# MoE stage of a Flamingo block: router matmul in plain fp32, normalised activations staged through `xT`, and the PSUM accumulator opened by matmul start flags instead of a memset

A Trainium2 kernel in raw Bass, reviewed for correctness before it was run.

## The reference

~~~python
import numpy as np
import jax
import jax.numpy as jnp
def _softmax(x, axis=-1):
    return jax.nn.softmax(x, axis=axis)
def _gelu(x):
    return jax.nn.gelu(x, approximate=True)
def _silu(x):
    return jax.nn.silu(x)
def _sigmoid(x):
    return jax.nn.sigmoid(x)
def _layernorm(x, axis=-1, eps=1e-05):
    m = jnp.mean(x, axis=axis, keepdims=True)
    v = jnp.var(x, axis=axis, keepdims=True)
    return (x - m) / jnp.sqrt(v + eps)
def _scatter_add(tgt, idx, src, axis=0):
    return tgt.at[idx].add(src)
def _segment_sum(src, seg, n):
    return jax.ops.segment_sum(src, seg, n)
kernel_name = 'mk_flamingo_gated_d1_seqx_r8_1472a2'
def setup_inputs(seed: int=0):
    np.random.seed(seed)
    _w = jnp.asarray
    def _rec_inputs():
        import jax
        import jax.numpy as jnp
        _rk = jax.random.key(seed)
        x = 7.22e-05 + 1 * jax.random.normal(jax.random.fold_in(_rk, 1), (4, 256, 256), jnp.float32)
        _lenS = 256 - jax.random.randint(jax.random.fold_in(_rk, 7), (4,), 0, max(1, 256 // 4) + 1, jnp.int32)
        _lenS2 = 1601 - jax.random.randint(jax.random.fold_in(_rk, 8), (4,), 0, max(1, 1601 // 4) + 1, jnp.int32)
        _ctx_2048P = jax.random.normal(jax.random.fold_in(_rk, 11), (4, 16, 256), jnp.float32)
        _ctx_2048c = jax.random.dirichlet(jax.random.fold_in(_rk, 511), 0.3 * jnp.ones((16,), jnp.float32), (4, 1601))
        _ctx_2048t = jnp.einsum('bsk,bkd->bsd', _ctx_2048c, _ctx_2048P)
        _ctx_2048t = _ctx_2048t * jax.lax.rsqrt(jnp.mean(jnp.square(_ctx_2048t)) + 1e-12) * 0.953939
        ctx_2048 = -0.000514642 + 1.00011 * (_ctx_2048t + 0.3 * jax.random.normal(jax.random.fold_in(_rk, 611), (4, 1601, 256), jnp.float32))
        _g = jax.random.normal(jax.random.fold_in(_rk, 9001), (2, 1), jnp.float32)
        _g = jnp.sign(_g) * jnp.maximum(jnp.abs(_g), 1.0) + (_g == 0) * 1.0
        g_xattn = _g[0]
        g_ffn = _g[1]
        return (x, ctx_2048, g_xattn, g_ffn)
    x, ctx_2048, g_xattn, g_ffn = _rec_inputs()
    def _L0_xattn_setup():
        import jax, jax.numpy as jnp
        import numpy as np
        D_MODEL = 256
        NUM_HEADS = 16
        HEAD_DIM = D_MODEL // NUM_HEADS
        def _fq_sym(x, axis):
            s = jnp.max(jnp.abs(x), axis=axis, keepdims=True) / 127.0
            s = jnp.maximum(s, 1e-08)
            q = jnp.clip(jnp.round(x / s), -127.0, 127.0) * s
            return x + jax.lax.stop_gradient(q - x)
        def _fq_unsigned(x, axis):
            s = jnp.max(x, axis=axis, keepdims=True) / 255.0
            s = jnp.maximum(s, 1e-08)
            q = jnp.clip(jnp.round(x / s), 0.0, 255.0) * s
            return x + jax.lax.stop_gradient(q - x)
        key = jax.random.key(seed)
        ks = jax.random.split(key, 8)
        B, N, M, C = (2, 256, 64, D_MODEL)
        return {'x': jax.random.normal(ks[0], (B, N, C), jnp.float32), 'cond': jax.random.normal(ks[1], (B, M, C), jnp.float32), 'Wq': jax.random.normal(ks[2], (C, C), jnp.float32) * 0.02, 'bq': jnp.zeros((C,), jnp.float32), 'Wkv': jax.random.normal(ks[3], (C, 2 * C), jnp.float32) * 0.02, 'bkv': jnp.zeros((2 * C,), jnp.float32), 'Wp': jax.random.normal(ks[4], (C, C), jnp.float32) * 0.02, 'bp': jnp.zeros((C,), jnp.float32)}
    _L0_xattn_all = _L0_xattn_setup()
    _L0_xattn_in = {k: v for k, v in _L0_xattn_all.items() if k in ('Wq', 'bq', 'Wkv', 'bkv', 'Wp', 'bp')}
    del _L0_xattn_all
    def _L0_ffn_setup():
        import jax, jax.numpy as jnp
        import numpy as np
        from jax import lax
        B, S, H = (1, 256, 256)
        E, I, TOP_K = (64, 64, 8)
        SHARED_I = 64
        key = jax.random.key(seed)
        ks = jax.random.split(key, 8)
        sc = 0.02
        return {'hidden_states': jax.random.normal(ks[0], (B, S, H), jnp.float32), 'router_w': jax.random.normal(ks[1], (E, H), jnp.float32) * sc, 'gate_up_proj': jax.random.normal(ks[2], (E, 2 * I, H), jnp.float32) * sc, 'down_proj': jax.random.normal(ks[3], (E, H, I), jnp.float32) * sc, 'shared_gate_w': jax.random.normal(ks[4], (SHARED_I, H), jnp.float32) * sc, 'shared_up_w': jax.random.normal(ks[5], (SHARED_I, H), jnp.float32) * sc, 'shared_down_w': jax.random.normal(ks[6], (H, SHARED_I), jnp.float32) * sc, 'shared_expert_gate_w': jax.random.normal(ks[7], (1, H), jnp.float32) * sc}
    _L0_ffn_all = _L0_ffn_setup()
    _L0_ffn_in = {k: v for k, v in _L0_ffn_all.items() if k in ('router_w', 'gate_up_proj', 'down_proj', 'shared_gate_w', 'shared_up_w', 'shared_down_w', 'shared_expert_gate_w')}
    del _L0_ffn_all
    return {'x': x, 'ctx_2048': ctx_2048, 'g_xattn': g_xattn, 'g_ffn': g_ffn, 'L0_xattn_Wq': _L0_xattn_in['Wq'], 'L0_xattn_bq': _L0_xattn_in['bq'], 'L0_xattn_Wkv': _L0_xattn_in['Wkv'], 'L0_xattn_bkv': _L0_xattn_in['bkv'], 'L0_xattn_Wp': _L0_xattn_in['Wp'], 'L0_xattn_bp': _L0_xattn_in['bp'], 'L0_ffn_router_w': _L0_ffn_in['router_w'], 'L0_ffn_gate_up_proj': _L0_ffn_in['gate_up_proj'], 'L0_ffn_down_proj': _L0_ffn_in['down_proj'], 'L0_ffn_shared_gate_w': _L0_ffn_in['shared_gate_w'], 'L0_ffn_shared_up_w': _L0_ffn_in['shared_up_w'], 'L0_ffn_shared_down_w': _L0_ffn_in['shared_down_w'], 'L0_ffn_shared_expert_gate_w': _L0_ffn_in['shared_expert_gate_w']}
def reference(x, ctx_2048, g_xattn, g_ffn, L0_xattn_Wq, L0_xattn_bq, L0_xattn_Wkv, L0_xattn_bkv, L0_xattn_Wp, L0_xattn_bp, L0_ffn_router_w, L0_ffn_gate_up_proj, L0_ffn_down_proj, L0_ffn_shared_gate_w, L0_ffn_shared_up_w, L0_ffn_shared_down_w, L0_ffn_shared_expert_gate_w):
    import jax
    import jax.numpy as jnp
    def _L0_xattn_ref(x, cond, Wq, bq, Wkv, bkv, Wp, bp):
        import jax, jax.numpy as jnp
        import numpy as np
        D_MODEL = 256
        NUM_HEADS = 16
        HEAD_DIM = D_MODEL // NUM_HEADS
        def _fq_sym(x, axis):
            s = jnp.max(jnp.abs(x), axis=axis, keepdims=True) / 127.0
            s = jnp.maximum(s, 1e-08)
            q = jnp.clip(jnp.round(x / s), -127.0, 127.0) * s
            return x + jax.lax.stop_gradient(q - x)
        def _fq_unsigned(x, axis):
            s = jnp.max(x, axis=axis, keepdims=True) / 255.0
            s = jnp.maximum(s, 1e-08)
            q = jnp.clip(jnp.round(x / s), 0.0, 255.0) * s
            return x + jax.lax.stop_gradient(q - x)
        B, N, C = x.shape
        H, hd = (NUM_HEADS, HEAD_DIM)
        q = (x @ Wq + bq).reshape(1, B * N, H, hd)
        kv = (cond @ Wkv + bkv).reshape(1, -1, 2, H, hd)
        k, v = (kv[:, :, 0], kv[:, :, 1])
        scale = 1.0 / np.sqrt(hd).astype(np.float32)
        q = jnp.transpose(q * scale, (0, 2, 1, 3))
        k = jnp.transpose(k, (0, 2, 1, 3))
        v = jnp.transpose(v, (0, 2, 1, 3))
        q = _fq_sym(q, axis=-1)
        k = _fq_sym(k, axis=-1)
        v = _fq_sym(v, axis=2)
        attn = jnp.einsum('bhqd,bhkd->bhqk', q, k)
        attn = jax.nn.softmax(attn.astype(jnp.float32), axis=-1)
        attn = _fq_unsigned(attn, axis=-1)
        out = jnp.einsum('bhqk,bhkd->bhqd', attn, v)
        out = jnp.transpose(out, (0, 2, 1, 3)).reshape(B, N, C)
        return out @ Wp + bp
    def _L0_ffn_ref(hidden_states, router_w, gate_up_proj, down_proj, shared_gate_w, shared_up_w, shared_down_w, shared_expert_gate_w):
        import jax, jax.numpy as jnp
        import numpy as np
        from jax import lax
        B, S, H = (1, 256, 256)
        E, I, TOP_K = (64, 64, 8)
        SHARED_I = 64
        b, s, h_dim = hidden_states.shape
        h = hidden_states.reshape(-1, h_dim)
        T = h.shape[0]
        shared = jnp.dot(jax.nn.silu(jnp.dot(h, shared_gate_w.T)) * jnp.dot(h, shared_up_w.T), shared_down_w.T)
        shared = jax.nn.sigmoid(jnp.dot(h, shared_expert_gate_w.T)) * shared
        logits = jnp.dot(h, router_w.T)
        probs = jax.nn.softmax(logits.astype(jnp.float32), axis=-1)
        top_vals, top_idx = lax.top_k(probs, TOP_K)
        top_vals = top_vals / jnp.sum(top_vals, axis=-1, keepdims=True)
        top_vals = top_vals.astype(h.dtype)
        comb = jnp.zeros((T, E), h.dtype).at[jnp.arange(T)[:, None], top_idx].add(top_vals)
        def body(acc, xs):
            wgu, wd, w_e = xs
            g, u = jnp.split(jnp.dot(h, wgu.T), 2, axis=-1)
            eo = jnp.dot(jax.nn.silu(g) * u, wd.T)
            return (acc + eo * w_e[:, None], None)
        expert_out, _ = lax.scan(body, jnp.zeros_like(h), (gate_up_proj, down_proj, comb.T))
        return (expert_out + shared).reshape(b, s, h_dim)
    x = x + jnp.tanh(g_xattn[0]) * _L0_xattn_ref(_layernorm(x, axis=-1), ctx_2048, L0_xattn_Wq, L0_xattn_bq, L0_xattn_Wkv, L0_xattn_bkv, L0_xattn_Wp, L0_xattn_bp)
    x = x + jnp.tanh(g_ffn[0]) * _L0_ffn_ref(_layernorm(x, axis=-1), L0_ffn_router_w, L0_ffn_gate_up_proj, L0_ffn_down_proj, L0_ffn_shared_gate_w, L0_ffn_shared_up_w, L0_ffn_shared_down_w, L0_ffn_shared_expert_gate_w)
    return x
_drawn_inputs = setup_inputs
def setup_inputs(seed=0):
    import zlib
    import numpy as np
    out = dict(_drawn_inputs(seed))
    spreads = {'L0_xattn_bq': (0.0, 0.8), 'L0_xattn_bkv': (0.0, 0.317), 'L0_xattn_bp': (0.0, 0.1)}
    factors = {'ctx_2048': 3.148,
     'L0_xattn_Wq': 8.0,
     'L0_xattn_Wkv': 3.095,
     'L0_ffn_router_w': 8.0,
     'L0_ffn_gate_up_proj': 8.0,
     'L0_ffn_down_proj': 8.0,
     'L0_ffn_shared_gate_w': 8.0,
     'L0_ffn_shared_up_w': 8.0,
     'L0_ffn_shared_down_w': 8.0,
     'L0_ffn_shared_expert_gate_w': 8.0}
    for name, (base, spread) in spreads.items():
        noise = np.random.default_rng([zlib.crc32(name.encode()), seed]).standard_normal(out[name].shape)
        drawn = base * np.exp(spread * noise) if base else spread * noise
        out[name] = jnp.asarray(drawn.astype(out[name].dtype))
    for name, factor in factors.items():
        out[name] = (out[name] * factor).astype(out[name].dtype)
    return out
~~~

## The kernel before

This version passed the check below.

Parts that the change does not touch are left out, as marked.

~~~python
from contextlib import ExitStack
import concourse.bass as bass
from concourse import mybir
F32 = mybir.dt.float32
F32R = mybir.dt.float32r
BF16 = mybir.dt.bfloat16
U8 = mybir.dt.uint8
U32 = mybir.dt.uint32
ALU = mybir.AluOpType
ACT = mybir.ActivationFunctionType
AX = mybir.AxisListType
P = 128
D = 256
KD = D // P
H = 16
HD = D // H
NQ = 1024
QT = NQ // P
NK = 6404
KC = 512
NKC = NK // KC
TAIL = NK - NKC * KC
TAILW = TAIL // 4
VT = 4 * (NKC + 1)
PARTS = 3
QR = PARTS * HD
HP = 64
SC = 1024
FIRST = (NK - KC) % SC
SCS = [(0, FIRST)] + [(a, SC) for a in range(FIRST, NK - KC, SC)] + [(NK - KC, KC)]
NSC = len(SCS)
UNITS = H * QT
STEPS = UNITS // 2
WG = 4
E = 64
I = 64
EG = 4
NEG = E // EG
TOPK = 8
RW = E + 2
ROUND = 1.5 * 2.0 ** 23
LN255 = 5.541263545158426
LN_EPS = 1e-5
QMIN = 1e-8
def last_axis(ap, n):
    return ap.unsqueeze(len(ap.shape)).broadcast_to(list(ap.shape) + [n])
def middle_axis(ap, n):
    return ap.unsqueeze(1).broadcast_to([ap.shape[0], n, ap.shape[1]])
def product(nc, out, stationary, moving, start, stop, **kw):
    (a_hi, a_lo), (b_hi, b_lo) = stationary, moving
    nc.tensor.matmul(out, a_hi, b_hi, start=start, stop=False, **kw)
    nc.tensor.matmul(out, a_hi, b_lo, start=False, stop=False, **kw)
    return nc.tensor.matmul(out, a_lo, b_hi, start=False, stop=stop, **kw)
class Steps:
    def __init__(self, engine, sem, base=0):
# ... lines 56 to 60 left out
LN_STEPS = 8
VAR_STEP = 3
# ... lines 63 to 85 left out
def projections(nc, io, keep, scratch):
    x, ident, sv, sq, v, kT, qT, heads_in = (keep[n] for n in ("x", "ident", "sv", "sq", "v", "kT", "qT", "heads_in"))
    kT_d, qT_d = scratch
    with ExitStack() as ctx:
        def sb(name, shape, dt=F32):
            return ctx.enter_context(nc.sbuf_tensor(name, shape, dt))
        def psum(name, shape, dt=F32):
            return ctx.enter_context(nc.psum_tensor(name, shape, dt))
        def sem(name):
            return ctx.enter_context(nc.semaphore(name))
        NC = NKC + 1
        ITEMS = NC + 2
        VP = 4 * KC
        VPS = [(a, min(VP, NK - a)) for a in range(0, NK, VP)]
# ... lines 100 to 167 left out
        LK = 5
        ctx_view = io["ctxT"].rearrange("(k p) n -> p k n", p=P)
        @block.sync
        def _(sp):
            def load(c, par, width):
                sp.dma_start(ctxc[:, par, :, 0:width],
                             ctx_view[:, :, bass.ds(c * KC, width)]).then_inc(ctx_in[par], 16)
            def store(n, par, dram, at, width):
                sp.wait_ge(turned_taken, n + 1)
                for half in range(2):
# ... lines 178 to 215 left out
        @block.gpsimd
        def _(pool):
            pool.memset(parts[:, :, :, :, :].rearrange("p a b h n -> p (a b h n)").bitcast(U32), 0).then_inc(consts, 1)
            pool.memset(v[:, :, VT - 4:VT, :], 0.0).then_inc(consts, 1)
            pool.memset(kT[:, :, :].rearrange("p a n -> p (a n)").bitcast(U32), 0).then_inc(consts, 1)
            pool.memset(qT[:, :, :].rearrange("p a n -> p (a n)").bitcast(U32), 0).then_inc(consts, 1)
            def residuals(c, par):
                pool.wait_ge(hi_done, c + 1)
                if not (isinstance(c, int) and c == 0):
                    pool.wait_ge(kparts, c)
                pool.tensor_tensor(kres[:, :, :].rearrange("p i (h e) -> p i h e", h=H),
                                   kq[:, par].rearrange("p i (h e) -> p i h e", h=H),
                                   parts[:, par, :, :, 0:HD], ALU.subtract).then_inc(res_done, 1)
                pool.wait_ge(mid_done, c + 1)
                pool.tensor_tensor(parts[:, par, :, :, 2 * HD:3 * HD],
                                   kres[:, :, :].rearrange("p i (h e) -> p i h e", h=H),
                                   parts[:, par, :, :, HD:2 * HD], ALU.subtract).then_inc(kparts, 1)
            residuals(0, 0)
            residuals(1, 1)
# ... lines 235 to 238 left out
            for n, (a, w) in enumerate(VPS):
                pool.wait_ge(v_shifted, n + 1)
                if n >= 2:
                    pool.wait_ge(v_turned, 4 * (n - 1))
                pool.tensor_scalar(vint[n % 2][:, 1, 0:w], vT[:, 1, a:a + w], -ROUND, 1.0,
                                   ALU.add, ALU.mult).then_inc(v_rounded2, 1)
        @block.scalar
        def _(act):
            act.wait_ge(qsteps, VAR_STEP)
            nc.scalar.activation(ln[:, 1, :], ln[:, 0, :], ACT.Sqrt).then_inc(root, 1)
            for k in range(KD):
                act.wait_ge(hT_turned, k + 1)
                nc.scalar.copy(hT[:, k, :], ptf[:, k * NQ:(k + 1) * NQ]).then_inc(hT_ready, 1)
            def chunk(c, par, width=KC):
                act.wait_ge(kq_ready, c + 1)
# ... lines 254 to 265 left out
            def evacuate_item(n, par, uses):
                act.wait_ge(turned_ready, n + 1)
                if not (isinstance(uses, int) and uses == 0):
                    act.wait_ge(stored[par], 32 * uses)
                nc.scalar.copy(turned[:, par, :, :], pt[:, :, :]).then_inc(turned_taken, 1)
            act.wait_ge(w_loaded, 48)
            act.wait_ge(consts, 2)
# ... lines 273 to 291 left out
        def _(pe):
            def project_k(c, par, width, loads):
# ... lines 294 to 296 left out
                for i in range(-(-width // P)):
                    m = min(P, width - i * P)
                    for k in range(KD):
                        mm = nc.tensor.matmul(pk[0:m, i, :], ctxc[:, par, k, i * P:i * P + m], wkv[:, k, 0:D],
                                              start=(k == 0), stop=(k == KD - 1))
                mm.then_inc(k_ready, 1)
            def project_v(c, par, width):
                if not (isinstance(c, int) and c == 0):
                    pe.wait_ge(v_taken, c)
                for n in range(KD):
                    for k in range(KD):
                        mm = nc.tensor.matmul(pv[:, n, 0:width], wkv[:, k, D + n * P:D + (n + 1) * P],
                                              ctxc[:, par, k, 0:width], start=(k == 0), stop=(k == KD - 1))
                mm.then_inc(v_ready, 1)
            def turn(n, par):
                if isinstance(n, int) and n == 0:
# ... lines 313 to 315 left out
                if isinstance(n, int) and n < 4:
                    pe.wait_ge(kparts if n < 2 else qparts, n % 2 + 1)
                else:
                    pe.wait_ge(kparts, n - 1)
                for i in range(4):
                    for g in range(H // 2):
                        mm = nc.tensor.transpose(
                            pt[:, g, i * P:(i + 1) * P],
                            parts[:, par, i, 2 * g:2 * g + 2, :].rearrange("p a b -> p (a b)"), identb[:, :])
                mm.then_inc(turned_ready, 1)
            pe.wait_ge(w_loaded, 48)
            project_k(0, 0, KC, 1)
            project_v(0, 0, KC)
            pe.wait_ge(h_ready, 1)
            for k in range(KD):
                for t in range(QT):
                    mm = nc.tensor.transpose(ptf[:, k * NQ + t * P:k * NQ + (t + 1) * P],
                                             h[:, t, k * P:(k + 1) * P], ident[:, :])
                mm.then_inc(hT_turned, 1)
            project_k(1, 1, KC, 1)
            pe.wait_ge(hT_ready, KD)
            pe.wait_ge(wq_loaded, 16)
            for t in range(QT):
                for k in range(KD):
                    mm = nc.tensor.matmul(ptf[:, t * D:(t + 1) * D], hT[:, k, t * P:(t + 1) * P], wq[:, k, :],
                                          start=(k == 0), stop=(k == KD - 1))
            mm.then_inc(q_ready, 1)
            project_v(1, 1, KC)
            turn(0, 0)
# ... lines 345 to 360 left out
            for t in range(NC):
# ... lines 362 to 368 left out
                for b in range(4):
                    for k in range(KD):
                        a = (t % 4) * 4 * P + b
                        mm = nc.tensor.transpose(pt[0:m, 2 * (t % 4) + b // 2, (b % 2) * D + k * P:][:, 0:P],
                                                 vint[n % 2][:, k, a:a + 4 * m - 3:4], identb[:, :])
                mm.then_inc(v_turned, 1)
        @block.vector
        def _(dve):
# ... lines 377 to 399 left out
            def v_maxima(c, width=KC):
                dve.wait_ge(v_taken, c + 1)
                nc.vector.tensor_reduce(vm[:, :, bass.ds(c, 1)].rearrange("p k o -> p (k o)"),
                                        vT[:, :, bass.ds(c * KC, width)], AX.X, ALU.max,
                                        apply_absolute_value=True).then_inc(v_max, 1)
            dve.wait_ge(w_loaded, 48)
            quantise(0, 0)
# ... lines 407 to 438 left out
            for n, (a, w) in enumerate(VPS):
# ... lines 440 to 446 left out
                nc.vector.tensor_scalar(vint[n % 2][:, 0, 0:w], vT[:, 0, a:a + w], ROUND, None,
                                        ALU.subtract).then_inc(v_rounded, 1)
def attention(nc, keep, scratch):
    ident, sq, o, sums, v, kT, qT, heads_in = (keep[n] for n in ("ident", "sq", "o", "sums", "v", "kT", "qT", "heads_in"))
    kT_d, qT_d = scratch
    LOOP = 8
    ORDER = [WG - 1] + list(range(WG - 1))
    LAG_T, LAG_PV = 2, 3
    with ExitStack() as ctx:
        def sb(name, shape, dt=F32):
            return ctx.enter_context(nc.sbuf_tensor(name, shape, dt))
        def psum(name, shape, dt=F32):
            return ctx.enter_context(nc.psum_tensor(name, shape, dt))
        def sem(name):
            return ctx.enter_context(nc.semaphore(name))
# ... lines 462 to 519 left out
        def _(pe):
            def scores(u, par, j, early, c):
# ... lines 522 to 527 left out
                for b in range(a, a + w, KC):
                    m = min(KC, a + w - b)
                    mm = nc.tensor.matmul(ps[:, buffer(j, c), b - a:b - a + m], qT[:, par, j * P:(j + 1) * P],
                                          kT[:, par, b:b + m], start=True, stop=True)
                mm.then_inc(scored, 1)
            def buffer(j, c):
                return (NSC * j + c) % 2
            def turn(w_, j, g, early):
# ... lines 536 to 544 left out
                for t in range(4 * g, min(4 * g + 4, NKC + 1)):
                    m = min(P, NK // 4 - t * P)
                    mm = nc.tensor.transpose(out[0:m, (t % 4) * P:(t % 4 + 1) * P], ew[:, t * P:t * P + m],
                                             ident[:, :])
                mm.then_inc(turned, 1)
            def weigh(w_, k, loads, n, early):
                par, j = k // 2, k % 2
# ... lines 552 to 561 left out
                if n == WG - 1:
                    mm.then_inc(weighed, 1)
            def unit(i, k, early=False):
                u, par, j = 4 * i + k, k // 2, k % 2
# ... lines 566 to 630 left out
        @block.gpsimd
        def _(pool):
            def unpack(w_, j, early):
                if not early:
                    pool.wait_ge(weighed, w_ - 1)
                for n, g in enumerate(ORDER):
                    pool.wait_ge(wordsd, WG * w_ + n + 1)
                    pool.sem_inc(pool_passed, 1)
                    m, a, b = (P, 4 * g, 4 * g + 4) if g < WG - 1 else (TAILW, NKC, NKC + 1)
# ... lines 640 to 649 left out
        def _(dve):
# ... lines 651 to 653 left out
            def maximum(u, j):
                dve.wait_ge(copied, NSC * (u + 1))
                nc.vector.tensor_reduce(nmax[:, j:j + 1], smax[:, j, :], AX.X, ALU.max, negate=True).then_inc(max_ready, 1)
            def make_bias(u, j):
                dve.wait_ge(max_ready, u + 1)
# ... lines 659 to 681 left out
def ffn(nc, io, keep):
    x, ident, sv, o, sums = keep["x"], keep["ident"], keep["sv"], keep["o"], keep["sums"]
    with ExitStack() as ctx:
        def sb(name, shape, dt=F32):
            return ctx.enter_context(nc.sbuf_tensor(name, shape, dt))
        def psum(name, shape, dt=F32):
            return ctx.enter_context(nc.psum_tensor(name, shape, dt))
        def sem(name):
            return ctx.enter_context(nc.semaphore(name))
# ... lines 691 to 693 left out
        gates = sb("gates", [P, 2])
        tgates = sb("tgates", [P, 2])
        rsum = sb("rsum", [P, UNITS])
        wps = sb("wps", [P, KD, D])
        on = sb("on", [P, QT, D])
        xT = sb("xT", [P, KD, NQ])
        hT_hi = sb("hT_hi", [P, KD, NQ], F32R)
        hT_lo = sb("hT_lo", [P, KD, NQ], F32R)
        y = sb("y", [P, QT, D])
        stats = sb("stats2", [P, QT, 6])
        mv = sb("mv2", [P, QT, 2])
        ln = sb("ln2", [P, 4, QT])
        router = sb("router", [P, KD, RW])
        router_hi = sb("router_hi", [P, KD, RW], F32R)
        router_lo = sb("router_lo", [P, KD, RW], F32R)
        lmax = sb("lmax", [P, QT])
        probs = sb("probs", [P, QT, E])
        psums = sb("psums", [P, QT])
        top = sb("top", [P, QT, TOPK])
        rest = sb("rest", [P, QT, E])
        sig = sb("sig", [P, QT])
        share = sb("share", [P, QT, E + 1])
        PIECE, WP = 2 * EG * I, KD + 1
        weights = sb("weights", [P, 2, WP, PIECE])
        weights_hi = sb("weights_hi", [P, 2, WP, PIECE], F32R)
        weights_lo = sb("weights_lo", [P, 2, WP, PIECE], F32R)
        th = sb("th", [P, 2, EG * I])
# ... lines 721 to 724 left out
        aT_lo = sb("aT_lo", [P, 2, 2 * P], F32R)
        pacc = psum("pacc", [P, QT, D])
        pgu = psum("pgu", [P, 2, 2 * EG * I])
        pat = psum("pat", [P, 2, KC])
        wide = pacc[:, :, :].rearrange("p t d -> p (t d)")
        loaded = sem("loaded3")
        tanhs = sem("tanhs")
        steps = sem("steps3")
        o_ready = sem("o_ready")
        turned = sem("turned3")
        xT_ready = sem("xT_ready")
        hT_high = sem("hT_high")
        hT_ready = sem("hT_ready3")
        root = sem("root3")
        proj = sem("proj")
        wp_ready = sem("wp_ready")
        h_ready = sem("h_ready3")
        routed = sem("routed")
        shifted = sem("shifted")
        exped = sem("exped3")
        share_ready = sem("share_ready")
        w_in = [sem("w_in0"), sem("w_in1")]
        w_hi = sem("w_hi")
        w_split = sem("w_split")
        router_split = sem("router_split")
        gu_ready = sem("gu_ready")
        th_ready = sem("th_ready")
        gl_ready = sem("gl_ready")
        gu_done = sem("gu_done")
        a_ready = sem("a_ready")
        a_turned = sem("a_turned")
        aT_high = sem("aT_high")
        aT_ready = sem("aT_ready")
        added = sem("added")
        xb_ready = sem("xb_ready")
        zeroed = sem("zeroed")
        y_ready = sem("y_ready")
        out_done = sem("out_done")
        block = ctx.enter_context(nc.Block())
        NU = (NEG + 1) * QT
        LAG_T, LAG_D = 2, 3
        HT = QT // 2
        LN_BASE = (2, 2 + LN_STEPS + 1)
        SPLIT_AT = (3, 4, 5)
        @block.sync
        def _(sp):
            for dst, src in ((wp[:, :, :], io["Wp"].rearrange("(k p) n -> p k n", p=P)),
                             (bp[:, :], io["bp"].broadcast_to([P, D])),
                             (gates[:, 0:1], io["g_xattn"].broadcast_to([P, 1])),
                             (gates[:, 1:2], io["g_ffn"].broadcast_to([P, 1])),
                             (router[:, :, :], io["router"].rearrange("(k p) n -> p k n", p=P))):
                sp.dma_start(dst, src).then_inc(loaded, 16)
            def load(g, par):
# ... lines 778 to 796 left out
            sp.wait_ge(out_done, 32)
        @block.tensor
        def _(pe):
            def turn_rows(half):
                for k in range(KD):
                    for t in range(HT):
                        mm = nc.tensor.transpose(wide[:, (2 * half + k) * KC + t * P:][:, 0:P],
                                                 on[:, HT * half + t, k * P:(k + 1) * P], ident[:, :])
                    mm.then_inc(turned, 1)
            for half in range(2):
                pe.wait_ge(o_ready, half + 1)
                turn_rows(half)
            pe.wait_ge(wp_ready, KD)
            for half in range(2):
                pe.wait_ge(xT_ready, KD * (half + 1))
                for t in range(HT * half, HT * (half + 1)):
                    for k in range(KD):
                        mm = nc.tensor.matmul(pacc[:, t, :], xT[:, k, t * P:(t + 1) * P], wps[:, k, :],
                                              start=(k == 0), stop=(k == KD - 1))
                mm.then_inc(proj, 1)
            for half in range(2):
                pe.wait_ge(h_ready, half + 1)
                turn_rows(half)
            pe.wait_ge(router_split, 2)
            for half in range(2):
                pe.wait_ge(hT_ready, KD * (half + 1))
                for t in range(HT):
                    for k in range(KD):
                        at = (HT * half + t) * P
                        mm = product(nc, pat[:, half, t * P:t * P + RW], [h[:, k, at:at + P] for h in (hT_hi, hT_lo)],
                                     [r[:, k, :] for r in (router_hi, router_lo)], start=(k == 0), stop=(k == KD - 1))
            mm.then_inc(routed, 1)
            def gate_up(n, g, g_par, t, early, width=2 * EG * I):
                if t == 0:
                    pe.wait_ge(w_split, WP * g + KD)
                if not (early and n < 2):
                    pe.wait_ge(gu_done, n - 1)
                for k in range(KD):
                    mm = product(nc, pgu[:, t % 2, 0:width], [h[:, k, t * P:(t + 1) * P] for h in (hT_hi, hT_lo)],
                                 [w[:, g_par, k, 0:width] for w in (weights_hi, weights_lo)],
                                 start=(k == 0), stop=(k == KD - 1))
                mm.then_inc(gu_ready, 1)
            def turn(n, b, early, width=EG * I):
                pe.wait_ge(a_ready, n + 1)
                if not (early and n < 2):
                    pe.wait_ge(aT_ready, n - 1)
                for k in range(-(-width // P)):
                    m = min(P, width - k * P)
                    mm = nc.tensor.transpose(pat[0:m, b, k * P:(k + 1) * P], act_in[:, b, k * P:k * P + m], ident[:, :])
                mm.then_inc(a_turned, 1)
            def add(n, b, g, t, g_par, early, width=EG * I):
                if t == 0:
                    pe.wait_ge(w_split, WP * (g + 1))
                if early and n == 0:
                    pe.wait_ge(zeroed, 1)
                pe.wait_ge(aT_ready, n + 1)
                for k in range(-(-width // P)):
                    m = min(P, width - k * P)
                    mm = product(nc, pacc[:, t, :], [a[0:m, b, k * P:(k + 1) * P] for a in (aT_hi, aT_lo)],
                                 [w[0:m, g_par, KD, k * D:(k + 1) * D] for w in (weights_hi, weights_lo)],
                                 start=False, stop=False, skip_group_check=True)
                mm.then_inc(added, 1)
            def group(base, g, g_par, early, last=False):
                for t in range(QT):
                    n = base + t
                    gate_up(n, g, g_par, t, early, 2 * I if last else 2 * EG * I)
                    if not (early and n < LAG_T):
                        turn(n - LAG_T, t % 2, early, I if last and t >= LAG_T else EG * I)
                    if not (early and n < LAG_D):
                        same = t >= LAG_D
                        add(n - LAG_D, (t - LAG_D) % 2, g if same else g - 1, (t - LAG_D) % QT,
                            g_par if same else 1 - g_par, early, I if last and same else EG * I)
            group(0, 0, 0, True)
            group(QT, 1, 1, False)
            with pe.Fori(1, NEG // 2) as i:
                for par in range(2):
                    group(2 * QT * i + QT * par, 2 * i + par, par, False)
            group(NEG * QT, NEG, 0, False, last=True)
            for t in range(LAG_D):
                n = NU + t
# ... lines 877 to 880 left out
        def _(act):
# ... lines 882 to 885 left out
            def split_weights(g, par, piece):
                if piece == 0:
                    act.wait_ge(w_in[par], 32 * (g // 2 + 1))
                    if not (isinstance(g, int) and g < 2):
                        act.wait_ge(gu_ready, QT * (g - 1))
                if piece == KD and not (isinstance(g, int) and g < 2):
                    act.wait_ge(added, QT * (g - 1))
                nc.scalar.copy(weights_hi[:, par, piece, :], weights[:, par, piece, :]).then_inc(w_hi, 1)
            for half in range(2):
                cols = slice(half * KC, (half + 1) * KC)
                for k in range(KD):
                    act.wait_ge(turned, KD * half + k + 1)
                    nc.scalar.copy(xT[:, k, cols], wide[:, (2 * half + k) * KC:][:, 0:KC]).then_inc(xT_ready, 1)
            nc.scalar.copy(router_hi[:, :, :], router[:, :, :]).then_inc(router_split, 1)
            for g in range(2):
                for piece in range(WP):
                    split_weights(g, g, piece)
            for half in range(2):
                act.wait_ge(steps, LN_BASE[half] + VAR_STEP)
                ts = slice(HT * half, HT * (half + 1))
                nc.scalar.activation(ln[:, 1, ts], ln[:, 0, ts], ACT.Sqrt).then_inc(root, 1)
            for half in range(2):
                cols = slice(half * KC, (half + 1) * KC)
                for k in range(KD):
                    act.wait_ge(turned, KD * (2 + half) + k + 1)
                    nc.scalar.copy(hT_hi[:, k, cols], wide[:, (2 * half + k) * KC:][:, 0:KC]).then_inc(hT_high, 1)
            act.wait_ge(shifted, 1)
            nc.scalar.activation(probs[:, :, :], probs[:, :, :], ACT.Exp).then_inc(exped, 1)
            nc.scalar.activation(sig[:, :], sig[:, :], ACT.Tanh, scale=0.5).then_inc(exped, 1)
            def tanh(n, b, early, width=EG * I):
                act.wait_ge(gu_ready, n + 1)
                if not (early and n < 2):
                    act.wait_ge(gl_ready, n - 1)
                nc.scalar.activation(th[:, b, 0:width], pgu[:, b, 0:width], ACT.Tanh, scale=0.5).then_inc(th_ready, 1)
            def take(n, b, early, width=EG * I):
                act.wait_ge(a_turned, n + 1)
                if not (early and n < 2):
                    act.wait_ge(added, n - 1)
                m, w = (P, width) if width > P else (width, P)
                nc.scalar.copy(aT_hi[0:m, b, 0:w], pat[0:m, b, 0:w]).then_inc(aT_high, 1)
            def unit(n, g, par, t):
                tanh(n, t % 2, False)
                take(n - 2, t % 2, False)
                if t in SPLIT_AT:
                    split_weights(g + 1, 1 - par, SPLIT_AT.index(t))
            tanh(0, 0, True)
            tanh(1, 1, True)
            for n in range(2, 4):
                tanh(n, n % 2, False)
# ... lines 935 to 949 left out
        def _(pool):
            def weigh(n, b, t, col, early, experts=EG):
                pool.wait_ge(gu_done, n + 1)
                if not (early and n < 2):
                    pool.wait_ge(a_turned, n - 1)
                w = experts * I
                nc.gpsimd.tensor_tensor(act_in[:, b, 0:w].rearrange("p (e i) -> p e i", e=experts),
                                        gu[:, b, 0:w].rearrange("p (e i) -> p e i", e=experts),
                                        last_axis(share[:, t, bass.ds(col, experts)], I), ALU.mult).then_inc(a_ready, 1)
            def rest_of(par, piece, g):
                pool.wait_ge(w_hi, WP * g + piece + 1)
                nc.gpsimd.tensor_tensor(weights_lo[:, par, piece, :], weights[:, par, piece, :],
                                        weights_hi[:, par, piece, :].bitcast(F32), ALU.subtract).then_inc(w_split, 1)
            def group(g, par, early=False):
                for t in range(QT):
                    weigh(QT * g + t, t % 2, t, EG * g, early)
                    if t in SPLIT_AT and not early:
                        rest_of(1 - par, SPLIT_AT.index(t), g + 1)
            pool.wait_ge(loaded, 16 * 5)
            pool.wait_ge(tanhs, 1)
            nc.gpsimd.tensor_scalar(bpg[:, :], bp[:, :], tgates[:, 0:1], 0.0, ALU.mult, ALU.add).then_inc(xb_ready, 1)
            pool.wait_ge(xb_ready, 1)
            for half in range(2):
                ts = slice(HT * half, HT * (half + 1))
                nc.gpsimd.tensor_tensor(y[:, ts, :], x[:, ts, :], middle_axis(bpg[:, :], HT), ALU.add).then_inc(xb_ready, 1)
            for g in range(2):
                for piece in range(WP):
                    rest_of(g, piece, g)
            pool.wait_ge(share_ready, 1)
            group(0, 0, True)
            group(1, 1)
            with pool.Fori(1, NEG // 2) as i:
                for par in range(2):
                    group(2 * i + par, par)
            for t in range(QT):
                weigh(NEG * QT + t, t % 2, t, E, False, 1)
        @block.vector
        def _(dve):
            c = Steps(dve, steps)
            c.then(nc.vector.reciprocal(rsum[:, :], sums[:, :]))
            rs = rsum[:, :].rearrange("p (g h j) -> p g j h", h=H, j=2)
            ov = o[:, :].rearrange("p (g h j d) -> p g j h d", h=H, j=2, d=HD)
            for t in range(QT):
                done = nc.vector.tensor_tensor(on[:, t, :].rearrange("p (h d) -> p h d", h=H), ov[:, t // 2, t % 2],
                                               last_axis(rs[:, t // 2, t % 2], HD), ALU.mult)
                if t % HT == HT - 1:
                    done.then_inc(o_ready, 1)
            dve.wait_ge(xb_ready, 3)
            for half in range(2):
                tiles = range(HT * half, HT * (half + 1))
                ts = slice(HT * half, HT * (half + 1))
                dve.wait_ge(proj, half + 1)
                c.then(nc.vector.scalar_tensor_tensor(x[:, ts, :], pacc[:, ts, :], tgates[:, 0:1], y[:, ts, :],
                                                      ALU.mult, ALU.add))
                assert c.n == LN_BASE[half]
                layernorm(nc, dve, c, x, stats, mv, ln, on, root, h_ready, tiles, half + 1)
            dve.wait_ge(router_split, 1)
            nc.vector.tensor_tensor(router_lo[:, :, :], router[:, :, :], router_hi[:, :, :].bitcast(F32),
                                    ALU.subtract).then_inc(router_split, 1)
            for half in range(2):
                cols = slice(half * KC, (half + 1) * KC)
                for k in range(KD):
                    dve.wait_ge(hT_high, KD * half + k + 1)
                    nc.vector.tensor_tensor(hT_lo[:, k, cols], wide[:, (2 * half + k) * KC:][:, 0:KC],
                                            hT_hi[:, k, cols].bitcast(F32), ALU.subtract).then_inc(hT_ready, 1)
            dve.wait_ge(routed, 1)
            logits = pat[:, :, :].rearrange("p b (t n) -> p (b t) n", n=P)
            c.then(nc.vector.tensor_reduce(lmax[:, :], logits[:, :, 0:E], AX.X, ALU.max))
            nc.vector.tensor_copy(sig[:, :], logits[:, :, E])
            nc.vector.tensor_tensor(probs[:, :, :], logits[:, :, 0:E], last_axis(lmax[:, :], E),
                                    ALU.subtract).then_inc(shifted, 1)
            dve.wait_ge(exped, 2)
            c.then(nc.vector.tensor_reduce(psums[:, :], probs[:, :, :], AX.X, ALU.add))
            c.then(nc.vector.reciprocal(psums[:, :], psums[:, :]))
            c.then(nc.vector.tensor_tensor(probs[:, :, :], probs[:, :, :], last_axis(psums[:, :], E), ALU.mult))
            for t in range(QT):
                done = nc.vector.max(top[:, t, :], probs[:, t, :])
            c.then(done)
            for t in range(QT):
                done = nc.vector.match_replace(rest[:, t, :], top[:, t, :], probs[:, t, :], -1.0)
            c.then(done)
            c.then(nc.vector.tensor_reduce(lmax[:, :], top[:, :, :], AX.X, ALU.add))
            c.then(nc.vector.reciprocal(lmax[:, :], lmax[:, :]))
            c.then(nc.vector.tensor_scalar(lmax[:, :], lmax[:, :], 0.5, None, ALU.mult))
            c.then(nc.vector.scalar_tensor_tensor(probs[:, :, :], rest[:, :, :], 0.0, probs[:, :, :], ALU.is_lt, ALU.mult))
            nc.vector.tensor_tensor(share[:, :, 0:E], probs[:, :, :], last_axis(lmax[:, :], E), ALU.mult)
            nc.vector.tensor_scalar(share[:, :, E], sig[:, :], 1.0, 0.25, ALU.add, ALU.mult).then_inc(share_ready, 1)
            nc.vector.memset(pacc[:, :, :], 0.0).then_inc(zeroed, 1)
            def times(n, b, early, width=EG * I):
                dve.wait_ge(th_ready, n + 1)
                if not (early and n < 1):
                    dve.wait_ge(gu_done, n)
                nc.vector.scalar_tensor_tensor(gl[:, b, 0:width], th[:, b, 0:width], 1.0, pgu[:, b, 0:width],
                                               ALU.add, ALU.mult).then_inc(gl_ready, 1)
                dve.wait_ge(gl_ready, n + 1)
                if not (early and n < 2):
                    dve.wait_ge(a_ready, n - 1)
                nc.vector.tensor_tensor(gu[:, b, 0:width], gl[:, b, 0:width], pgu[:, b, width:2 * width],
                                        ALU.mult).then_inc(gu_done, 1)
            def rest_of(n, b, early, width=EG * I):
                dve.wait_ge(aT_high, n + 1)
                if not (early and n < 2):
                    dve.wait_ge(added, n - 1)
                m, w = (P, width) if width > P else (width, P)
                nc.vector.tensor_tensor(aT_lo[0:m, b, 0:w], pat[0:m, b, 0:w], aT_hi[0:m, b, 0:w].bitcast(F32),
                                        ALU.subtract).then_inc(aT_ready, 1)
            for n in range(4):
                times(n, n % 2, n < 2)
                if n >= 2:
                    rest_of(n - 2, n % 2, True)
            with dve.Fori(2, NEG * QT // 2) as i:
                for b in range(2):
# ... lines 1062 to 1072 left out
def program(nc, io):
    with ExitStack() as ctx:
        def sb(name, shape, dt=F32):
            return ctx.enter_context(nc.sbuf_tensor(name, shape, dt))
        keep = {
# ... lines 1078 to 1084 left out
            "heads_in": [ctx.enter_context(nc.semaphore(f"heads_in{j}")) for j in range(2)],
# ... lines 1086 to 1088 left out
        scratch = (nc.dram_tensor("kT_parts", (H, QR, NK), BF16, kind="Internal").ap(),
                   nc.dram_tensor("qT_parts", (H, QR, NQ), BF16, kind="Internal").ap())
# ... lines 1091 to 1093 left out
def kernel(**inputs):
    import numpy as np
    import concourse.bacc as bacc
    from concourse.bass_utils import run_bass_kernel_spmd
    g = {k: np.asarray(a) for k, a in inputs.items()}
    gu = g["L0_ffn_gate_up_proj"].reshape(NEG, EG, 2, I, D)
    arrays = {
        "x": g["x"].reshape(NQ, D),
        "ctxT": g["ctx_2048"].reshape(NK, D).T,
        "eye": np.eye(P, dtype=np.float32),
        "Wq": g["L0_xattn_Wq"], "bq": g["L0_xattn_bq"].reshape(1, D),
        "Wkv": g["L0_xattn_Wkv"], "bkv": g["L0_xattn_bkv"].reshape(1, 2 * D),
        "bv": g["L0_xattn_bkv"][D:].reshape(KD, P).T,
        "Wp": g["L0_xattn_Wp"], "bp": g["L0_xattn_bp"].reshape(1, D),
        "g_xattn": g["g_xattn"].reshape(1, 1), "g_ffn": g["g_ffn"].reshape(1, 1),
        "router": np.concatenate([g["L0_ffn_router_w"], g["L0_ffn_shared_expert_gate_w"],
                                  g["L0_ffn_shared_expert_gate_w"]], 0).T,
        "gate_up": gu.transpose(0, 4, 2, 1, 3).reshape(NEG, D, 2 * EG * I),
        "down": g["L0_ffn_down_proj"].transpose(0, 2, 1).reshape(NEG, EG * I, D),
        "shared_gate_up": np.concatenate([g["L0_ffn_shared_gate_w"], g["L0_ffn_shared_up_w"]], 0).T,
        "shared_down": g["L0_ffn_shared_down_w"].T,
    }
    nc = bacc.Bacc("TRN2", target_bir_lowering=False, num_devices=1)
    io, feed = {}, {}
    for name, a in arrays.items():
        feed[f"in_{name}"] = np.ascontiguousarray(a)
        io[name] = nc.dram_tensor(f"in_{name}", a.shape, mybir.dt.from_np(a.dtype), kind="ExternalInput").ap()
    io["out"] = nc.dram_tensor("out_x", (NQ, D), F32, kind="ExternalOutput").ap()
    program(nc, io)
# ... lines 1123 to 1125 left out
~~~

## The change

The change shortens the path from the second layernorm to the expert loop. ScalarE copies the transposed activations out of PSUM into `xT`, which the output projection no longer needs, so the router runs as one fp32 matmul on `xT` and `router` with no hi/lo split. `hT_hi` and `hT_lo` are then built from `xT` in SBUF by ScalarE and GpSimd while the routing proceeds. The zeroing of `pacc` on VectorE goes away: the first expert matmul of each token tile starts its accumulation with `start=True`.

~~~diff
--- before.py
+++ after.py
@@ -36,9 +36,8 @@
 I = 64
 EG = 4
 NEG = E // EG
 TOPK = 8
-RW = E + 2
 ROUND = 1.5 * 2.0 ** 23
 LN255 = 5.541263545158426
 LN_EPS = 1e-5
 QMIN = 1e-8
@@ -702,11 +701,9 @@
         y = sb("y", [P, QT, D])
         stats = sb("stats2", [P, QT, 6])
         mv = sb("mv2", [P, QT, 2])
         ln = sb("ln2", [P, 4, QT])
-        router = sb("router", [P, KD, RW])
-        router_hi = sb("router_hi", [P, KD, RW], F32R)
-        router_lo = sb("router_lo", [P, KD, RW], F32R)
+        router = sb("router", [P, KD, E + 1])
         lmax = sb("lmax", [P, QT])
         probs = sb("probs", [P, QT, E])
         psums = sb("psums", [P, QT])
         top = sb("top", [P, QT, TOPK])
@@ -745,9 +742,8 @@
         share_ready = sem("share_ready")
         w_in = [sem("w_in0"), sem("w_in1")]
         w_hi = sem("w_hi")
         w_split = sem("w_split")
-        router_split = sem("router_split")
         gu_ready = sem("gu_ready")
         th_ready = sem("th_ready")
         gl_ready = sem("gl_ready")
         gu_done = sem("gu_done")
@@ -756,9 +752,8 @@
         aT_high = sem("aT_high")
         aT_ready = sem("aT_ready")
         added = sem("added")
         xb_ready = sem("xb_ready")
-        zeroed = sem("zeroed")
         y_ready = sem("y_ready")
         out_done = sem("out_done")
         block = ctx.enter_context(nc.Block())
         NU = (NEG + 1) * QT
@@ -816,20 +811,21 @@
                 mm.then_inc(proj, 1)
             for half in range(2):
                 pe.wait_ge(h_ready, half + 1)
                 turn_rows(half)
-            pe.wait_ge(router_split, 2)
-            for half in range(2):
-                pe.wait_ge(hT_ready, KD * (half + 1))
+            for half in range(2):
+                pe.wait_ge(xT_ready, KD * (2 + half + 1))
                 for t in range(HT):
                     for k in range(KD):
                         at = (HT * half + t) * P
-                        mm = product(nc, pat[:, half, t * P:t * P + RW], [h[:, k, at:at + P] for h in (hT_hi, hT_lo)],
-                                     [r[:, k, :] for r in (router_hi, router_lo)], start=(k == 0), stop=(k == KD - 1))
+                        mm = nc.tensor.matmul(pat[:, half, t * P:t * P + E + 1], xT[:, k, at:at + P], router[:, k, :],
+                                              start=(k == 0), stop=(k == KD - 1))
             mm.then_inc(routed, 1)
             def gate_up(n, g, g_par, t, early, width=2 * EG * I):
                 if t == 0:
                     pe.wait_ge(w_split, WP * g + KD)
+                if early and n in (0, HT):
+                    pe.wait_ge(hT_ready, KD * (n // HT + 1))
                 if not (early and n < 2):
                     pe.wait_ge(gu_done, n - 1)
                 for k in range(KD):
                     mm = product(nc, pgu[:, t % 2, 0:width], [h[:, k, t * P:(t + 1) * P] for h in (hT_hi, hT_lo)],
@@ -846,16 +842,14 @@
                 mm.then_inc(a_turned, 1)
             def add(n, b, g, t, g_par, early, width=EG * I):
                 if t == 0:
                     pe.wait_ge(w_split, WP * (g + 1))
-                if early and n == 0:
-                    pe.wait_ge(zeroed, 1)
                 pe.wait_ge(aT_ready, n + 1)
                 for k in range(-(-width // P)):
                     m = min(P, width - k * P)
                     mm = product(nc, pacc[:, t, :], [a[0:m, b, k * P:(k + 1) * P] for a in (aT_hi, aT_lo)],
                                  [w[0:m, g_par, KD, k * D:(k + 1) * D] for w in (weights_hi, weights_lo)],
-                                 start=False, stop=False, skip_group_check=True)
+                                 start=(n < QT and k == 0) if early else False, stop=False, skip_group_check=True)
                 mm.then_inc(added, 1)
             def group(base, g, g_par, early, last=False):
                 for t in range(QT):
                     n = base + t
@@ -895,9 +889,8 @@
                 cols = slice(half * KC, (half + 1) * KC)
                 for k in range(KD):
                     act.wait_ge(turned, KD * half + k + 1)
                     nc.scalar.copy(xT[:, k, cols], wide[:, (2 * half + k) * KC:][:, 0:KC]).then_inc(xT_ready, 1)
-            nc.scalar.copy(router_hi[:, :, :], router[:, :, :]).then_inc(router_split, 1)
             for g in range(2):
                 for piece in range(WP):
                     split_weights(g, g, piece)
             for half in range(2):
@@ -907,9 +900,14 @@
             for half in range(2):
                 cols = slice(half * KC, (half + 1) * KC)
                 for k in range(KD):
                     act.wait_ge(turned, KD * (2 + half) + k + 1)
-                    nc.scalar.copy(hT_hi[:, k, cols], wide[:, (2 * half + k) * KC:][:, 0:KC]).then_inc(hT_high, 1)
+                    nc.scalar.copy(xT[:, k, cols], wide[:, (2 * half + k) * KC:][:, 0:KC]).then_inc(xT_ready, 1)
+            for half in range(2):
+                cols = slice(half * KC, (half + 1) * KC)
+                for k in range(KD):
+                    act.wait_ge(xT_ready, KD * (2 + half) + k + 1)
+                    nc.scalar.copy(hT_hi[:, k, cols], xT[:, k, cols]).then_inc(hT_high, 1)
             act.wait_ge(shifted, 1)
             nc.scalar.activation(probs[:, :, :], probs[:, :, :], ACT.Exp).then_inc(exped, 1)
             nc.scalar.activation(sig[:, :], sig[:, :], ACT.Tanh, scale=0.5).then_inc(exped, 1)
             def tanh(n, b, early, width=EG * I):
@@ -974,8 +972,14 @@
                 nc.gpsimd.tensor_tensor(y[:, ts, :], x[:, ts, :], middle_axis(bpg[:, :], HT), ALU.add).then_inc(xb_ready, 1)
             for g in range(2):
                 for piece in range(WP):
                     rest_of(g, piece, g)
+            for half in range(2):
+                cols = slice(half * KC, (half + 1) * KC)
+                for k in range(KD):
+                    pool.wait_ge(hT_high, KD * half + k + 1)
+                    nc.gpsimd.tensor_tensor(hT_lo[:, k, cols], xT[:, k, cols], hT_hi[:, k, cols].bitcast(F32),
+                                            ALU.subtract).then_inc(hT_ready, 1)
             pool.wait_ge(share_ready, 1)
             group(0, 0, True)
             group(1, 1)
             with pool.Fori(1, NEG // 2) as i:
@@ -1002,17 +1006,8 @@
                 c.then(nc.vector.scalar_tensor_tensor(x[:, ts, :], pacc[:, ts, :], tgates[:, 0:1], y[:, ts, :],
                                                       ALU.mult, ALU.add))
                 assert c.n == LN_BASE[half]
                 layernorm(nc, dve, c, x, stats, mv, ln, on, root, h_ready, tiles, half + 1)
-            dve.wait_ge(router_split, 1)
-            nc.vector.tensor_tensor(router_lo[:, :, :], router[:, :, :], router_hi[:, :, :].bitcast(F32),
-                                    ALU.subtract).then_inc(router_split, 1)
-            for half in range(2):
-                cols = slice(half * KC, (half + 1) * KC)
-                for k in range(KD):
-                    dve.wait_ge(hT_high, KD * half + k + 1)
-                    nc.vector.tensor_tensor(hT_lo[:, k, cols], wide[:, (2 * half + k) * KC:][:, 0:KC],
-                                            hT_hi[:, k, cols].bitcast(F32), ALU.subtract).then_inc(hT_ready, 1)
             dve.wait_ge(routed, 1)
             logits = pat[:, :, :].rearrange("p b (t n) -> p (b t) n", n=P)
             c.then(nc.vector.tensor_reduce(lmax[:, :], logits[:, :, 0:E], AX.X, ALU.max))
             nc.vector.tensor_copy(sig[:, :], logits[:, :, E])
@@ -1033,9 +1028,8 @@
             c.then(nc.vector.tensor_scalar(lmax[:, :], lmax[:, :], 0.5, None, ALU.mult))
             c.then(nc.vector.scalar_tensor_tensor(probs[:, :, :], rest[:, :, :], 0.0, probs[:, :, :], ALU.is_lt, ALU.mult))
             nc.vector.tensor_tensor(share[:, :, 0:E], probs[:, :, :], last_axis(lmax[:, :], E), ALU.mult)
             nc.vector.tensor_scalar(share[:, :, E], sig[:, :], 1.0, 0.25, ALU.add, ALU.mult).then_inc(share_ready, 1)
-            nc.vector.memset(pacc[:, :, :], 0.0).then_inc(zeroed, 1)
             def times(n, b, early, width=EG * I):
                 dve.wait_ge(th_ready, n + 1)
                 if not (early and n < 1):
                     dve.wait_ge(gu_done, n)
@@ -1105,10 +1099,9 @@
         "Wkv": g["L0_xattn_Wkv"], "bkv": g["L0_xattn_bkv"].reshape(1, 2 * D),
         "bv": g["L0_xattn_bkv"][D:].reshape(KD, P).T,
         "Wp": g["L0_xattn_Wp"], "bp": g["L0_xattn_bp"].reshape(1, D),
         "g_xattn": g["g_xattn"].reshape(1, 1), "g_ffn": g["g_ffn"].reshape(1, 1),
-        "router": np.concatenate([g["L0_ffn_router_w"], g["L0_ffn_shared_expert_gate_w"],
-                                  g["L0_ffn_shared_expert_gate_w"]], 0).T,
+        "router": np.concatenate([g["L0_ffn_router_w"], g["L0_ffn_shared_expert_gate_w"]], 0).T,
         "gate_up": gu.transpose(0, 4, 2, 1, 3).reshape(NEG, D, 2 * EG * I),
         "down": g["L0_ffn_down_proj"].transpose(0, 2, 1).reshape(NEG, EG * I, D),
         "shared_gate_up": np.concatenate([g["L0_ffn_shared_gate_w"], g["L0_ffn_shared_up_w"]], 0).T,
         "shared_down": g["L0_ffn_shared_down_w"].T,
~~~

## The check

The check is the build for the chip, then a run in the instruction-level simulator with its race detector on. The run must end, and the outputs must be finite and agree with the reference within bounds. The ways it can end:

A. it passes
B. a data race: two accesses to the same memory (SBUF, PSUM or DRAM) that nothing orders, a PSUM bank conflict among them
C. a semaphore race: a wait that different increments can meet, or an increment or clear that is not ordered with a wait and can change what the wait sees
D. deadlock or hang: instructions wait on each other for ever, whether the build finds the cycle, the simulator stops, or the run times out
E. NaN or inf turns up in an output or on the way
F. wrong values: finite, but they differ from the reference by more than the check allows
G. a read of memory that was never written or still holds another tile's data, or an access out of bounds
H. the build refuses the kernel: no space, an operand or instruction that the hardware rules do not allow, or a check of the builder such as low-precision accumulation
I. the chip stops the program with an error

## The review, before the run

**Reuse of `xT`: safe.** The projection matmuls read `xT`, and ScalarE later overwrites it with normalised rows. That write waits for `turned` at 5 to 8. Those transposes wait for `h_ready`, which follows `proj` for the same half. Column ranges match by half.

**`xT_ready`: safe.** ScalarE makes 4 increments in the first pass and 4 in the second. PE waits for 2 and 4, then `KD * (2 + half + 1)` = 6 and 8. ScalarE's own waits before the `hT_hi` copies are 5 to 8.

**`hT_high` and `hT_ready`: safe.** There are four increments each. GpSimd waits for 1 to 4. `gate_up` waits for 2 at n = 0 and 4 at n = HT = 4, before the matching columns are read. GpSimd finishes six `rest_of` calls first; those depend only on the early weight splits, so no cycle appears.

**Router: safe on the visible lines.** Width is E + 1 = 65 in the tile, the host array and the PSUM slice. Plain fp32 operands are already used with `wps`. PE no longer waits on `router_split`. Its `wp_ready` and `xT_ready` waits follow ScalarE, which must already have waited for the router load in order to copy it before. DVE reads of `pat` still precede PE's next write through `share_ready` and `a_ready`.

**Removal of `zeroed`: ordering is safe.** All ScalarE reads of `wide` finish before PE passes `xT_ready` 8, and DVE no longer reads `wide`. No race or bank conflict on `pacc` follows.

**Accumulator state in `pacc`: the least trusted place.** `pacc` is `[P, QT, D]` fp32. One tile is 1 KiB, so tiles (0,1), (2,3), (4,5) and (6,7) each share a 2 KiB bank. The Trainium skill's "PSUM — Partial Sum Buffer" page says a starting matmul clears the written bits of the whole bank in the quadrants it writes. It also says a later non-starting matmul overwrites where the bit is clear.

The new flag is `start=(n < QT and k == 0) if early else False`.
- n = 0 starts tile 0 and finishes its group-0 sum.
- n = 1 starts tile 1 in the same bank and clears tile 0's bits, leaving the data.
- n = 8 (group 1, tile 0) issues its first product with `start=False`, finds the bits clear and overwrites.

Tile 0 therefore loses experts 0 to 3. Tile 2 loses them the same way through n = 3. The old code avoided this because, with `start=False` on every add, no start cleared a neighbour's bits; its memset made the first add safe, since overwriting and adding onto zero give the same. The projection into the same `pacc` is not hurt, because each tile's sum finishes before its neighbour starts and is never resumed.

**The flag also misses three tiles.** `group(0, 0, 0, True)` issues adds only for n = 0 to 4, since LAG_D = 3. Adds 5, 6 and 7 come from `group(QT, 1, 1, False)` with `early` false, so they never start.
- Tile 5 is saved by tile 4's start in the same bank.
- Bank 3 (tiles 6 and 7) gets no start at all. It last held `turn_rows(1)` output, fp32 transposes that set bits.
- If each transpose starts its own group, the bits of the last one survive: columns 384 to 511, the second half of tile 7. Normalised activations are added there. If transposes do not clear, both tiles are polluted.

**Size of the error.** A token picks 8 of 64 experts, so about 40% of rows in tiles 0 and 2 would lose an expert if choices were even. The weights are scaled by 8, and |tanh(g)| is at least 0.76. Stale values in tile 7 are of order 1. Both are far above rounding, and all stay finite. `skip_group_check=True` silences the group check. A simulator that cleared bits only per element would still leave tiles 5 to 7 adding onto stale data.

**Numerics otherwise:** the fp32 router is no less precise than the split one.

A 2%, B 2%, C 1%, D 1%, E 1%, F 91%, G 1%, H 1%

Forecast: F

## The result

The version gave wrong values.

~~~text
output 0 (4, 256, 256): relative error 9.937e-02 (under 2e-2 is asked for); farthest at (1, 53, 43): 0.8199370503425598 for 23.398578643798828
~~~

## The repair

A later version passed the same check. Against the failing version:

~~~diff
--- before.py
+++ after.py
@@ -747,18 +747,19 @@
         th_ready = sem("th_ready")
         gl_ready = sem("gl_ready")
         gu_done = sem("gu_done")
         a_ready = sem("a_ready")
         a_turned = sem("a_turned")
         aT_high = sem("aT_high")
         aT_ready = sem("aT_ready")
         added = sem("added")
         xb_ready = sem("xb_ready")
+        zeroed = sem("zeroed")
         y_ready = sem("y_ready")
         out_done = sem("out_done")
         block = ctx.enter_context(nc.Block())
         NU = (NEG + 1) * QT
         LAG_T, LAG_D = 2, 3
         HT = QT // 2
         LN_BASE = (2, 2 + LN_STEPS + 1)
         SPLIT_AT = (3, 4, 5)
         @block.sync
@@ -837,24 +838,26 @@
                 if not (early and n < 2):
                     pe.wait_ge(aT_ready, n - 1)
                 for k in range(-(-width // P)):
                     m = min(P, width - k * P)
                     mm = nc.tensor.transpose(pat[0:m, b, k * P:(k + 1) * P], act_in[:, b, k * P:k * P + m], ident[:, :])
                 mm.then_inc(a_turned, 1)
             def add(n, b, g, t, g_par, early, width=EG * I):
                 if t == 0:
                     pe.wait_ge(w_split, WP * (g + 1))
+                if early and n == 0:
+                    pe.wait_ge(zeroed, 1)
                 pe.wait_ge(aT_ready, n + 1)
                 for k in range(-(-width // P)):
                     m = min(P, width - k * P)
                     mm = product(nc, pacc[:, t, :], [a[0:m, b, k * P:(k + 1) * P] for a in (aT_hi, aT_lo)],
                                  [w[0:m, g_par, KD, k * D:(k + 1) * D] for w in (weights_hi, weights_lo)],
-                                 start=(n < QT and k == 0) if early else False, stop=False, skip_group_check=True)
+                                 start=False, stop=False, skip_group_check=True)
                 mm.then_inc(added, 1)
             def group(base, g, g_par, early, last=False):
                 for t in range(QT):
                     n = base + t
                     gate_up(n, g, g_par, t, early, 2 * I if last else 2 * EG * I)
                     if not (early and n < LAG_T):
                         turn(n - LAG_T, t % 2, early, I if last and t >= LAG_T else EG * I)
                     if not (early and n < LAG_D):
                         same = t >= LAG_D
@@ -1001,18 +1004,20 @@
             dve.wait_ge(xb_ready, 3)
             for half in range(2):
                 tiles = range(HT * half, HT * (half + 1))
                 ts = slice(HT * half, HT * (half + 1))
                 dve.wait_ge(proj, half + 1)
                 c.then(nc.vector.scalar_tensor_tensor(x[:, ts, :], pacc[:, ts, :], tgates[:, 0:1], y[:, ts, :],
                                                       ALU.mult, ALU.add))
                 assert c.n == LN_BASE[half]
                 layernorm(nc, dve, c, x, stats, mv, ln, on, root, h_ready, tiles, half + 1)
+            dve.wait_ge(xT_ready, 4 * KD)
+            nc.vector.memset(pacc[:, :, :], 0.0).then_inc(zeroed, 1)
             dve.wait_ge(routed, 1)
             logits = pat[:, :, :].rearrange("p b (t n) -> p (b t) n", n=P)
             c.then(nc.vector.tensor_reduce(lmax[:, :], logits[:, :, 0:E], AX.X, ALU.max))
             nc.vector.tensor_copy(sig[:, :], logits[:, :, E])
             nc.vector.tensor_tensor(probs[:, :, :], logits[:, :, 0:E], last_axis(lmax[:, :], E),
                                     ALU.subtract).then_inc(shifted, 1)
             dve.wait_ge(exped, 2)
             c.then(nc.vector.tensor_reduce(psums[:, :], probs[:, :, :], AX.X, ALU.add))
             c.then(nc.vector.reciprocal(psums[:, :], psums[:, :]))
~~~

## Which parts matter

Each of these was run through the same check:

- only the part of the repair at lines 756 to 756 (from `y_ready = sem("y_ready")`) of the failing version: gave wrong values, as before
- only the part of the repair at lines 851 to 851 (from `start=(n < QT and k == 0) if early else False, stop=False, skip_group_`) of the failing version: gave wrong values ("output 0 (4, 256, 256): relative error 8.810e-02 (under 2e-2 is asked for); farthest at (3, 198, 223): -2.8685452938079834 for 1.155914068222046")
- the repair without its part at lines 846 to 846 (from `pe.wait_ge(aT_ready, n + 1)`) of the failing version: passed the check
- the repair without its part at lines 851 to 851 (from `start=(n < QT and k == 0) if early else False, stop=False, skip_group_`) of the failing version: gave wrong values, as before
- the repair without its part at lines 1010 to 1010 (from `dve.wait_ge(routed, 1)`) of the failing version: deadlocked ("DeadlockException: Deadlock detected! / simulate(): machine quiescent with 5 timeline(s) still parked — deadlock: /   core 0 I-3430: parked on SemWait { wait: SyncWait { sync_type: semaphore, id: 180, ant_name: Some("zeroed"), wait_mode: sem_ge_imm, wait_value: Some(1), wait_reg: None }, receive_overhead_ns: 12 }")

## Why

**The fault.** The change dropped `nc.vector.memset(pacc[:, :, :], 0.0)` and opened the sums in `add` with `start=(n < QT and k == 0) if early else False`. Two things go wrong in `pacc`, which is `[P, QT, D]` in fp32. A token tile takes 256 × 4 = 1 KiB, so tiles (0,1), (2,3), (4,5) and (6,7) each share a 2 KiB bank.

**Lost sums.** The Trainium skill's "PSUM — Partial Sum Buffer" page says that a starting matmul clears the written bits of the whole bank in the quadrants it writes, and leaves the data. It also says that a matmul without start overwrites where the bit is clear.
- `add` with n = 0 completes group 0's sum in tile 0.
- n = 1 starts tile 1 and clears tile 0's bits.
- n = 8, group 1 on tile 0, finds them clear and overwrites.

Experts 0 to 3 are lost from tile 0, and from tile 2 through n = 3.

**Stale sums.** `LAG_D` is 3, so `group(0, 0, 0, True)` issues only adds 0 to 4. Adds 5, 6 and 7 come from `group(QT, 1, 1, False)` and never start. Tile 5 is saved by tile 4's start in its bank. Tiles 6 and 7 get no start, and their bank last held the transposes of `turn_rows(1)`.

**The message.** If tokens lie in runs of 128 (the lines that load and store them are left out), (1, 53, 43) is token 309, row 53 of tile 2. That is one of the two tiles that lose a group.

**What the runs decide.**
- The repair without its part at line 851 has the memset but keeps the start flags, and still fails. Over a zeroed `pacc`, flags that cleared only their own outputs would do no harm, so the loss comes from clearing the neighbour tile.
- The part at line 851 alone removes the flags and fails at 8.810e-02, so the stale contents must also go. With tokens in runs of 128, its worst point (3, 198, 223) is token 966, row 70 of tile 7. Column 256 + 223 = 479 of the bank lies in the last transposed block, 384 to 511. The gap is 4.02, which a stale normalised activation times tanh(g) can supply.

**What cures it.** Two parts are needed together: `start=False` at line 851 and the memset at line 1010. Adding onto zero and overwriting then give the same sum, whatever the bits hold. This is a cure, because every tile gets its full sum.

The declaration `zeroed = sem("zeroed")` only serves those lines, and alone it changes nothing. `pe.wait_ge(zeroed, 1)` is not needed for the check, since the repair passes without it. By code order, VectorE's increments of `aT_ready`, which PE awaits in `add`, come after the memset.

The repair without line 1010 deadlocks. PE's wait in `add` at n = 0 is then present, but the memset on VectorE, the only increment of `zeroed`, is absent.

`dve.wait_ge(xT_ready, 4 * KD)` holds the memset until all eight ScalarE copies out of `wide` are done. Leaving out that wait alone was not run.

The fp32 router and the SBUF split of `hT_hi` and `hT_lo` stay in the passing version and have nothing to do with the fault.

**Not settled.** The runs do not show how the 9.937e-02 divides between the two effects. Nor do they show whether each transpose clears its bank, and so how much of tiles 6 and 7 was polluted.

## On a chip

Yes. By the Trainium skill's "PSUM — Partial Sum Buffer" page, trn2 silicon clears the bits of the whole bank in the written quadrants, sets them after an fp32 transpose, and raises no error, so tiles 0 and 2 would lose their first group and at least part of the bank of tiles 6 and 7 would add onto old data. No run on a chip is shown.

## The review in hindsight

The review was right in both letter and cause. The deciding step was to turn the shape of `pacc` into banks ("One tile is 1 KiB") and then follow one tile across a group boundary: n = 0 starts, n = 1 clears, and "n = 8 (group 1, tile 0) issues its first product with `start=False`, finds the bits clear and overwrites". The run with the memset restored and the flags kept bears this out.

Counting the trips of `group` with `LAG_D = 3` exposed the second gap, "Bank 3 (tiles 6 and 7) gets no start at all". The run of line 851 alone, in which no bank gets a start, is in keeping with it: its worst point falls in tile 7's second half, the columns the review had named, given tokens in runs of 128.

It also kept ordering apart from values. It judged the removal of `zeroed` safe as an ordering matter, and the repair passes without that wait. It left open whether transposes clear the bank, and the runs do not settle that either.

## What to carry to other kernels

When a zeroing memset of a PSUM accumulator is replaced by start flags, work out how many output tiles share a 2 KiB bank and whether any of them is resumed after its neighbour starts. On trn2 a start clears the written bits of the whole bank in the quadrants it writes, so a sum already finished there is overwritten by its next matmul without start.
In a software-pipelined loop, count which trips really issue the first matmul of each tile. A flag tied to the first call misses those that the lag pushes into the next.
The memset and `start=False` on every matmul belong together: here either one without the other gave wrong values.
